# A change to a kernel

A Trainium2 kernel in raw Bass. Each change is traced through the code before it is run; then its result is given, and at the end why.

## The inputs

From the reference program:

~~~python
kernel_name = 'mk_sandwich_d1_jaxref_r8_681cf9'
_drawn_inputs = setup_inputs
def setup_inputs(seed: int=0):
    np.random.seed(seed)
    _w = jnp.asarray
    def _L0_attn_setup():
        import jax, jax.numpy as jnp
        import numpy as np
        H = 16
        NB = 64
        NH = 6
        key = jax.random.key(seed)
        k = jax.random.split(key, 6)
        E = 128
        B, S = (2, 256)
        return {'x': jax.random.normal(k[0], (B, S, E), jnp.float32), 'Wq': jax.random.normal(k[1], (E, E), jnp.float32) * E ** (-0.5), 'bq': jax.random.normal(k[2], (E,), jnp.float32) * 0.02, 'Wv': jax.random.normal(k[3], (E, E), jnp.float32) * E ** (-0.5), 'bv': jax.random.normal(k[4], (E,), jnp.float32) * 0.02, 'hyperplanes': jax.random.normal(k[5], (E // H + 1, NH), jnp.float32)}
    _L0_attn_in = _L0_attn_setup()
    def _L0_ffn_setup():
        import jax, jax.numpy as jnp
        import numpy as np
        D_IN, D_HID = (128, 512)
        def _ternary(key, shape):
            return jax.random.randint(key, shape, -1, 2).astype(jnp.float32)
        def _tlin(x, w, s):
            return jnp.einsum('bsi,oi->bso', x, w) * s
        key = jax.random.key(seed)
        ks = jax.random.split(key, 12)
        inv = lambda fan: 1.0 / np.sqrt(fan).astype(np.float32)
        return {'x': jax.random.normal(ks[0], (4, 256, D_IN), dtype=jnp.float32), 'w1_w': _ternary(ks[1], (D_HID, D_IN)), 'w1_s': jax.random.uniform(ks[2], (D_HID,), dtype=jnp.float32) * inv(D_IN), 'w2_w': _ternary(ks[3], (D_HID, D_IN)), 'w2_s': jax.random.uniform(ks[4], (D_HID,), dtype=jnp.float32) * inv(D_IN), 'h1_w': _ternary(ks[5], (D_HID, D_HID)), 'h1_s': jax.random.uniform(ks[6], (D_HID,), dtype=jnp.float32) * inv(D_HID), 'h2_w': _ternary(ks[7], (D_HID, D_HID)), 'h2_s': jax.random.uniform(ks[8], (D_HID,), dtype=jnp.float32) * inv(D_HID), 'w3_w': _ternary(ks[9], (D_IN, D_HID)), 'w3_s': jax.random.uniform(ks[10], (D_IN,), dtype=jnp.float32) * inv(D_HID)}
    _L0_ffn_in = _L0_ffn_setup()
    _d = {'L0_attn_x': _L0_attn_in['x'], 'L0_attn_Wq': _L0_attn_in['Wq'], 'L0_attn_bq': _L0_attn_in['bq'], 'L0_attn_Wv': _L0_attn_in['Wv'], 'L0_attn_bv': _L0_attn_in['bv'], 'L0_attn_hyperplanes': _L0_attn_in['hyperplanes'], 'L0_ffn_w1_w': _L0_ffn_in['w1_w'], 'L0_ffn_w1_s': _L0_ffn_in['w1_s'], 'L0_ffn_w2_w': _L0_ffn_in['w2_w'], 'L0_ffn_w2_s': _L0_ffn_in['w2_s'], 'L0_ffn_h1_w': _L0_ffn_in['h1_w'], 'L0_ffn_h1_s': _L0_ffn_in['h1_s'], 'L0_ffn_h2_w': _L0_ffn_in['h2_w'], 'L0_ffn_h2_s': _L0_ffn_in['h2_s'], 'L0_ffn_w3_w': _L0_ffn_in['w3_w'], 'L0_ffn_w3_s': _L0_ffn_in['w3_s']}
    _x0 = _d['L0_attn_x']
    _d['L0_attn_x'] = jax.random.normal(jax.random.fold_in(jax.random.key(seed), 1), (16, 512, 128), dtype=_x0.dtype)
    del _x0
    return _d
def setup_inputs(seed=0):
    import zlib
    import numpy as np
    out = dict(_drawn_inputs(seed))
    spreads = {}
    factors = {'L0_attn_bv': 3.199}
    for name, (base, spread) in spreads.items():
        noise = np.random.default_rng([zlib.crc32(name.encode()), seed]).standard_normal(out[name].shape)
        drawn = base * np.exp(spread * noise) if base else spread * noise
        out[name] = jnp.asarray(drawn.astype(out[name].dtype))
    for name, factor in factors.items():
        out[name] = (out[name] * factor).astype(out[name].dtype)
    return out
~~~

## The kernel

This version passes the check below. Parts that the changes do not touch are left out, as marked.

~~~python
from contextlib import ExitStack
import concourse.bass as bass
from concourse import mybir
FP32 = mybir.dt.float32
BF16 = mybir.dt.bfloat16
ALU = mybir.AluOpType
ACT = mybir.ActivationFunctionType
AXIS_X = mybir.AxisListType.X
P = 128
E = 128
H = 16
DH = E // H
NH = 6
BUCKETS = 2 ** NH
SEQ = 512
BATCH = 16
HID = 512
ST = SEQ // P
HT = HID // P
QUADS = H // 4
TILES = H * ST
QT = 4 * ST
PAIRS = QUADS // 2
HALF_W = 16
PAD_PITCH = (H // 2) * 32 + HALF_W
ROW_BANK = 1
PARTS = 3
ROTATED = 2 * PARTS - 1
KROWS = PARTS * PARTS * DH
VW = 32
ROW_RUNS = 3
RUN = 172
RUN_PITCH = 174
PADDED = ROW_RUNS * RUN
ROW_PITCH = ROW_RUNS * RUN_PITCH
EPS = 1e-5
CONSTS = 5
EXP_LOG_TABLE = "natural_log_exp_and_others"
GATE_SLOTS = (44, 45, 49, 50)
UP_SLOTS = (46, 48, 51, 52)
FIRST_HIDDEN_SLOTS = (56, 56, 58, 61, 62, 63, 64, 65, 65, 67, 67, 72, 73, 73, 75, 75)
SECOND_HIDDEN_SLOTS = (77, 78, 79, 80, 80, 83, 83, 88, 88, 89, 90, 91, 92, 95, 98, 98)
SILU_SLOTS = (42, 48)
MULTIPLY_SLOTS = (48, 48, 52, 52)
OUTPUT_SLOTS = (100, 101, 104, 104)
FIRST_GELU_SLOTS = (64, 70)
SECOND_GELU_SLOTS = (86, 96)
F_BANKS = 3
GATE_BANKS = (1, 2, 2, 0)
UP_BANKS = (0, 1, 1, 2)
FIRST_HIDDEN_BANKS = (0, 1, 2, 0)
SECOND_HIDDEN_BANKS = (1, 2, 0, 1)
OUTPUT_BANK = 2
PV_LAGS = (36, 36, 38, 38)
COPY_LAG = 35
TRANSPOSE_LAG = 40
DIVIDE_LAGS = (39, 40)
X_STATS_SLOT = 3
LATE_X_STATS_SLOT = 33
X_MOMENTS_SLOT = 24
LATE_X_MOMENTS_SLOT = 37
X_PREPARE_SLOT = 26
LATE_X_PREPARE_SLOT = 38
X_NORM_SLOT = 49
XNT_COPY_SLOT = 53
XNT_SLOT = 57
Q_COPY_SLOT = 57
Q_SLOT = 59
Q_HIGH_SLOT = 56
V_SLOT = 32
V_ADD_SLOT = 32
Q_REST_SLOT = 62
PROJ_SLOT = 25
BITS_SLOT = 26
Q_MIDDLE_SLOT = 57
BCOL_SLOT = 28
BCOL_COPY_SLOT = 28
Q_LOW_SLOT = 63
ROW_SLOT = 37
ROW_COPY_SLOT = 34
ATT_STATS_SLOT = 24
ATT_MOMENTS_SLOT = 25
ATT_PREPARE_SLOT = 27
ATT_BIAS_SLOT = 29
ATT_NORM_SLOT = 31
RESIDUAL_SLOT = 32
# ... lines 87 to 90 left out
YNT_SLOT = 41
YNT_COPY_SLOT = 38
FFN_SLOT = 38
END_SUM_SLOT = 42
END_PREPARE_SLOT = 49
END_NORM_SLOT = 55
Y2_SLOT = 62
SUB_SLOT = 13
EXP_SLOTS = (13, 13, 14, 16)
S_BANKS = 4
FIRST_ROWS = 2
RING = 48
GROUP = 2
GROUPS = H // GROUP
GT = GROUP * ST
STORE_SLOT = 4
LOAD_SLOT = 6
Q_STORE_SLOT = 34
FIRST_XNT_SLOT = 15
FIRST_Q_STORE_SLOT = 30
X_LOAD_SLOT = 1
ROW_STORE_SLOT = 41
STACK_SLOT = 6
FFN_LOAD_SLOT = 24
FFN_LOAD_STEP = 3
X_RES_SLOT = 44
OUT_SLOT = 63
def sandwich_kernel(nc, x, wqT, bq, wvT, bv, hyper_blocks, hyper_bias, w1T, w2T, h1T, h2T, scales, w3T, w3_s, out):
    ctx = ExitStack()
    with ctx:
        def sb(name, shape, dt=FP32):
            return ctx.enter_context(nc.sbuf_tensor(name, shape, dt))
        def bank(name):
            return ctx.enter_context(nc.psum_tensor(name, [P, SEQ], FP32))
        def sem(name):
            return ctx.enter_context(nc.semaphore(name))
        q_scratch = nc.dram_tensor("q_scratch", [BATCH, ROTATED * DH, H * SEQ], BF16, kind="Internal").ap()
        bucket_scratch = nc.dram_tensor("bucket_scratch", [BATCH, H * ROW_PITCH], BF16, kind="Internal").ap()
        max_scratch = nc.dram_tensor("max_scratch", [BATCH, H, SEQ], FP32, kind="Internal").ap()
        wq_sb = sb("wq_sb", [P, E])
        wv_sb = sb("wv_sb", [P, E])
        bq_sb = sb("bq_sb", [P, 1])
        bv_sb = sb("bv_sb", [P, ST * E])
        hyper_sb = sb("hyper_sb", [P, NH * H])
        hbias_sb = sb("hbias_sb", [NH * H, 1])
        weights_sb = sb("weights_sb", [NH * H, H])
        weights16 = sb("weights16", [NH * H, H], BF16)
        weights_wide = sb("weights_wide", [NH * H, FIRST_ROWS, P], BF16)
        w1_sb = sb("w1_sb", [P, HID])
        w2_sb = sb("w2_sb", [P, HID])
        h1_sb = sb("h1_sb", [P, HT, HID])
        h2_sb = sb("h2_sb", [P, HT, HID])
        w3_sb = sb("w3_sb", [P, HT, E])
# ... lines 144 to 156 left out
        bitsT = sb("bitsT", [NH * H, SEQ], BF16)
        brow16 = sb("brow16", [H, ROW_RUNS, RUN_PITCH], BF16)
        stat_stack = sb("stat_stack", [P, 2, 4, SEQ], BF16)
        mov_stack = sb("mov_stack", [P, 2, 4, SEQ], BF16)
        brow = sb("brow", [P, 2, 4, ROW_RUNS, RUN_PITCH], BF16)
        bcol = sb("bcol", [P, 2, ST, H])
        coeff = sb("coeff", [P, 3, PADDED], BF16)
        logits = sb("logits", [P, RING, SEQ])
        rowmax = sb("rowmax", [P, 2, P // ST])
        rowmax_T = sb("rowmax_T", [P, 2, P // ST])
        max_row = sb("max_row", [P, 2, GROUP, SEQ])
        v_pad = sb("v_pad", [P, 2, 2 * ST, PAD_PITCH])
        oT = sb("oT", [P, SEQ])
        rden = sb("rden", [P, ST, 8])
        spare = sb("spare", [P, 1])
        eps = sb("eps", [P, 1])
        att = sb("att", [P, ST, E])
        x_res = sb("x_res", [P, ST, E])
        att_stats = sb("att_stats", [P, ST, 6])
        att_mv = sb("att_mv", [P, ST, 2])
        att_log = sb("att_log", [P, ST])
        att_rstd = sb("att_rstd", [P, ST])
        att_bias = sb("att_bias", [P, ST])
        y1_log = sb("y1_log", [P, ST])
        y1_rstd = sb("y1_rstd", [P, ST])
        y1 = sb("y1", [P, 2, ST, E])
        end_square = sb("end_square", [P, 2, E])
        end_sum = sb("end_sum", [P, ST])
        end_log = sb("end_log", [P, ST])
        end_rstd = sb("end_rstd", [P, ST])
        ynT = sb("ynT", [P, SEQ])
        hid_a = sb("hid_a", [P, HT, SEQ])
        hid_b = sb("hid_b", [P, HT, SEQ])
        centre = hid_b[:, 0, 0:P]
        ffn = sb("ffn", [P, ST, E])
        s_bank = [bank(f"s_bank{n}") for n in range(S_BANKS)]
        f_bank = [bank(f"f_bank{n}") for n in range(F_BANKS)]
        aux_bank = bank("aux_bank")
        projection_in = sem("projection_in")
        ffn_in = sem("ffn_in")
        stacks_clear = sem("stacks_clear")
# ... lines 198 to 212 left out
        q_done = sem("q_done")
        v_psum = sem("v_psum")
        v_added = sem("v_added")
        proj_psum = sem("proj_psum")
        weights_built = sem("weights_built")
        weights_made = sem("weights_made")
        bits_done = sem("bits_done")
        bcol_done = sem("bcol_done")
        bcol_psum = sem("bcol_psum")
        brow_psum = sem("brow_psum")
        brow_done = sem("brow_done")
        q_part_steps = sem("q_part_steps")
        q_written = sem("q_written")
# ... lines 226 to 228 left out
        first_rows_clear = sem("first_rows_clear")
        first_rows_done = sem("first_rows_done")
        rows_loaded = [sem(f"rows_loaded{n}") for n in range(2)]
        scores_psum = sem("scores_psum")
        coeff_done = sem("coeff_done")
        logits_done = sem("logits_done")
        rowmax_clear = sem("rowmax_clear")
        rowmax_T_done = sem("rowmax_T_done")
        maxima_stored = sem("maxima_stored")
        maxima_loaded = [sem(f"maxima_loaded{n}") for n in range(2)]
        below_max_done = sem("below_max_done")
        probs_done = sem("probs_done")
        pv_psum = sem("pv_psum")
        oT_done = sem("oT_done")
        o_psum = sem("o_psum")
        rden_done = sem("rden_done")
        att_done = sem("att_done")
        x_res_loaded = sem("x_res_loaded")
        att_stats_done = sem("att_stats_done")
        att_mv_done = sem("att_mv_done")
        att_log_done = sem("att_log_done")
        att_rstd_done = sem("att_rstd_done")
        att_bias_done = sem("att_bias_done")
        normed_done = sem("normed_done")
        y1_done = sem("y1_done")
        y1_log_done = sem("y1_log_done")
        y1_rstd_done = sem("y1_rstd_done")
        end_square_done = sem("end_square_done")
        end_log_done = sem("end_log_done")
# ... lines 258 to 269 left out
        h2_done = sem("h2_done")
# ... lines 271 to 275 left out
        y2_done = sem("y2_done")
        out_stored = sem("out_stored")
        PROJECTION_DMAS = 6
        FFN_DMAS = 13
        STACK_DMAS = 2 * PARTS
        Q_DMAS = 2
        MAXIMA_DMAS = P // 32
        x_view = x.rearrange("b (s p) e -> b p s e", p=P)
        out_view = out.rearrange("b (s p) e -> b p s e", p=P)
        def tile_bank(k):
            return s_bank[k % S_BANKS]
        def ring(b, k):
            return (b * TILES + k) % RING
# ... lines 289 to 295 left out
        def projection_bank(p, n):
            return aux_bank if begun(p) else f_bank[n]
        def quads_at(i, k, lag, attend, feed):
            quad, slot = divmod(k - lag, QT)
            if slot == 0 and quad >= 0 and attend:
                return [(i, quad)]
            if slot == 0 and quad < 0 and feed:
                return [(i - 1, quad + QUADS)]
            return []
        def pairs_at(i, k, lag, attend, feed):
            return [(b, quad // 2) for b, quad in quads_at(i, k, lag, attend, feed) if quad % 2]
        def row_bank(p):
            return f_bank[ROW_BANK] if begun(p) else f_bank[2]
        def query_at(i, k, query):
            steps = []
            if query and not (i == -1 and k >= XNT_SLOT):
                steps.append((i + 2, k))
            if i == 0 and FIRST_XNT_SLOT <= k < FIRST_XNT_SLOT + TILES - XNT_SLOT:
                steps.append((1, k - FIRST_XNT_SLOT + XNT_SLOT))
            return steps
        def x_slot(p, steady, late):
            return late if isinstance(p, int) and p == 2 else steady
        def begun(b):
            return not isinstance(b, int) or b > 0
        def stages(eng, iteration):
            iteration(-2, query=True, project=False, attend=False, feed=False, finish=False)
            iteration(-1, query=True, project=True, attend=False, feed=False, finish=False)
            iteration(0, query=True, project=True, attend=True, feed=False, finish=False)
            iteration(1, query=True, project=True, attend=True, feed=True, finish=False)
            for i in range(2, BATCH - 2):
                iteration(i, query=True, project=True, attend=True, feed=True, finish=True)
            iteration(BATCH - 2, query=False, project=True, attend=True, feed=True, finish=True)
            iteration(BATCH - 1, query=False, project=False, attend=True, feed=True, finish=True)
            iteration(BATCH, query=False, project=False, attend=False, feed=True, finish=True)
            iteration(BATCH + 1, query=False, project=False, attend=False, feed=False, finish=True)
        block = ctx.enter_context(nc.Block())
        @block.sync
        def _(sp):
# ... lines 334 to 352 left out
            def load_parts(b, quad):
                slot = quad % 2
                cols = slice(quad * 4 * SEQ, (quad + 1) * 4 * SEQ)
                for i in range(PARTS):
                    rows = slice(i * PARTS * DH, (i + 1) * PARTS * DH)
                    sp.dma_start(mov_stack[rows, slot].rearrange("p h n -> p (h n)"),
                                 q_scratch[b][0:PARTS * DH, cols]).then_inc(stack_loaded[slot], 16)
                    if not begun(b) and quad == 0:
                        continue
                    sp.dma_start(stat_stack[rows, slot].rearrange("p h n -> p (h n)"),
                                 q_scratch[b][i * DH:(i + PARTS) * DH, cols]).then_inc(stack_loaded[slot], 16)
            def load_rows(b, quad):
                slot = quad % 2
                skip = FIRST_ROWS if not begun(b) and quad == 0 else 0
                pitched = slice((quad * 4 + skip) * ROW_PITCH, (quad + 1) * 4 * ROW_PITCH)
                sp.dma_start(brow[:, slot, skip:4].rearrange("p h r n -> p (h r n)"),
                             bucket_scratch[b:b + 1, pitched].broadcast_to([P, (4 - skip) * ROW_PITCH])
                             ).then_inc(rows_loaded[slot], 16)
            def store_query(p):
                sp.wait_ge(q_part_steps, 4 * (p + 1))
                for parts, row in ((PARTS, 0), (PARTS - 1, PARTS * DH)):
                    sp.dma_start(q_scratch[p][row:row + parts * DH, :].rearrange("(c d) (h n) -> (d h) c n", d=DH, h=H),
                                 q_parts[:, 0:parts, :]).then_inc(q_written, 16)
            def store_row(p):
                sp.wait_ge(brow_done, p + 1)
                sp.dma_start(bucket_scratch[p].rearrange("(h n) -> h n", h=H),
                             brow16[:].rearrange("h r n -> h (r n)")).then_inc(row_written, 16)
            def load_stacks(b, quad):
                load_parts(b, quad)
                load_rows(b, quad)
            def store_maxima(b, m):
                sp.wait_ge(rowmax_T_done, b * GROUPS + m + 1)
                for n in range(MAXIMA_DMAS):
                    sp.dma_start(max_scratch[b, m * GROUP:(m + 1) * GROUP].rearrange("h (t s) -> (h t) s", t=ST)[:, 32 * n:32 * (n + 1)],
                                 rowmax_T[32 * n:32 * n + GT, m % 2, :]).then_inc(maxima_stored, 16)
            def load_maxima(b, m):
                sp.wait_ge(maxima_stored, 16 * MAXIMA_DMAS * (b * GROUPS + m + 1))
                if b * GROUPS + m >= 2:
                    sp.wait_ge(below_max_done, b * GROUPS + m - 1)
                sp.dma_start(max_row[:, m % 2].rearrange("p h n -> p (h n)"),
                             max_scratch[b:b + 1, m * GROUP:(m + 1) * GROUP].rearrange("a h n -> a (h n)").broadcast_to([P, GROUP * SEQ])
                             ).then_inc(maxima_loaded[m % 2], 16)
            def store_output(g):
                sp.wait_ge(y2_done, g + 1)
                sp.dma_start(out_view[g], ffn[:]).then_inc(out_stored, 16)
            def iteration(i, query, project, attend, feed, finish):
                p, b, f, g = i + 1, i, i - 1, i - 2
                for k in range(TILES):
# ... lines 401 to 404 left out
                    if attend and k % QT == STACK_SLOT and k // QT + 1 < QUADS and (begun(b) or k >= QT):
                        quad = k // QT + 1
                        if begun(b) or quad > 1:
                            sp.wait_ge(logits_done, b * TILES + (quad - 1) * QT)
                        load_stacks(b, quad)
                    if project and k == (FIRST_Q_STORE_SLOT if i == 0 else Q_STORE_SLOT):
                        store_query(p)
                    if query and project and k == (FIRST_Q_STORE_SLOT - 2 if i == 0 else X_LOAD_SLOT):
                        sp.wait_ge(xnT_psum, p + 1)
                        sp.dma_start(x_in[:], x_view[p + 1]).then_inc(x_loaded, 16)
                    if attend and not feed and k >= FFN_LOAD_SLOT and (k - FFN_LOAD_SLOT) % FFN_LOAD_STEP == 0:
# ... lines 416 to 441 left out
        def _(pe):
# ... lines 443 to 481 left out
            def query_step(p, k, attend):
                if k == XNT_SLOT:
# ... lines 484 to 488 left out
                    for t in range(ST):
                        last = nc.tensor.transpose(aux_bank[:, t * P:(t + 1) * P], x_in[:, t, :], ident[:])
                    last.then_inc(xnT_psum, 1)
                if k == Q_SLOT:
                    pe.wait_ge(xnT_done, p + 1)
                    if not begun(p):
                        pe.wait_ge(projection_centred, 2)
                    nc.tensor.matmul(aux_bank[:], wq_sb[:], xnT[:], start=True, stop=True).then_inc(q_psum, 1)
            def project_step(p, k, attend):
                if k == PROJ_SLOT:
# ... lines 499 to 503 left out
                    nc.tensor.matmul(projection_bank(p, 0)[0:NH * H, :], hyper_sb[:], qT[:], start=True,
                                     stop=True).then_inc(proj_psum, 1)
                if k == BCOL_SLOT:
                    pe.wait_ge(weights_made, 1)
                    pe.wait_ge(bits_done, p + 1)
                    for t in range(ST):
                        last = nc.tensor.matmul(projection_bank(p, 0)[:, t * H:(t + 1) * H], bitsT[:, t * P:(t + 1) * P],
                                                weights16[:], start=True, stop=True)
                    last.then_inc(bcol_psum, 1)
                if k == V_SLOT:
                    if begun(p):
                        pe.wait_ge(bcol_done, p + 1)
                    for t in range(ST):
                        last = nc.tensor.matmul(projection_bank(p, 1)[:, t * P:(t + 1) * P], xnT[:, t * P:(t + 1) * P], wv_sb[:],
                                                start=True, stop=True)
                    last.then_inc(v_psum, 1)
                if k == ROW_SLOT:
                    if p > 2:
                        pe.wait_ge(h2_done, (p - 2) * HT)
                    if not attend:
                        pe.wait_ge(weights_made, 2)
                    else:
                        pe.wait_ge(bits_done, p + 1)
                    nc.tensor.matmul(row_bank(p)[0:H, :], weights16[:], bitsT[:], start=True,
                                     stop=True).then_inc(brow_psum, 1)
                    if not begun(p):
                        for h in range(FIRST_ROWS):
                            nc.tensor.matmul(s_bank[S_BANKS - FIRST_ROWS + h][:], weights_wide[:, h, :], bitsT[:],
                                             start=True, stop=True).then_inc(first_rows_psum, 1)
            def ffn_step(f, slot, finish):
                if slot == YNT_SLOT:
                    pe.wait_ge(yn_done, f + 1)
                    for t in range(ST):
                        last = nc.tensor.transpose(f_bank[0][:, t * P:(t + 1) * P], x_res[:, t, :], ident[:])
                    last.then_inc(ynT_psum, 1)
                for j in range(HT):
                    col = slice(j * P, (j + 1) * P)
# ... lines 541 to 604 left out
            def iteration(i, query, project, attend, feed, finish):
                if feed and not finish:
                    pe.wait_ge(ffn_in, 16 * FFN_DMAS)
                    pe.wait_ge(brow_done, i + 1)
                    for n, weights in enumerate((w1_sb, w2_sb)):
                        nc.tensor.matmul(f_bank[n][:], centre, weights[:], start=True,
                                         stop=True).then_inc(ffn_centred_psum, 1)
                for k in range(TILES):
                    if attend:
                        scores(i, k)
                    for j in range(ST):
                        for b, quad in quads_at(i, k, PV_LAGS[j], attend, feed):
                            weigh_values(b, quad, j, query, project)
                    for b, pair in pairs_at(i, k, TRANSPOSE_LAG, attend, feed):
                        transpose_output(b, pair)
                    for p, slot in query_at(i, k, query):
                        query_step(p, slot, p > 1)
                    if project:
                        project_step(i + 1, k, attend)
                    if finish:
                        ffn_step(i - 2, k + TILES, finish)
                    if feed:
                        ffn_step(i - 1, k, finish)
            stages(pe, iteration)
        @block.vector
        def _(dve):
            nc.vector.memset(rowmax[:], 0.0).then_inc(rowmax_clear, 1)
            nc.vector.memset(brow16[:], 0.0).then_inc(stacks_clear, 1)
            nc.vector.memset(brow[:, 0, 0:FIRST_ROWS, SEQ // RUN, SEQ % RUN:RUN], 0.0).then_inc(first_rows_clear, 1)
            nc.vector.memset(stat_stack[:], 0.0).then_inc(stacks_clear, 1)
            nc.vector.memset(mov_stack[:], 0.0).then_inc(stacks_clear, 1)
            def coefficients(b, k):
                h, t = divmod(k, ST)
                nc.vector.tensor_scalar(coeff[:, k % 3, :].rearrange("p (r n) -> p r n", r=ROW_RUNS),
                                        brow[:, h // 4 % 2, h % 4, :, 0:RUN], bcol[:, b % 2, t, h:h + 1],
                                        float(BUCKETS - 2), ALU.is_equal, ALU.add).then_inc(coeff_done, 1)
            def transpose_maxima(b, m):
                dve.wait_ge(logits_done, b * TILES + (m + 1) * GT)
                if b * GROUPS + m >= 2:
                    dve.wait_ge(maxima_stored, 16 * MAXIMA_DMAS * (b * GROUPS + m - 1))
                nc.vector.transpose(rowmax_T[:, m % 2, :], rowmax[:, m % 2, :]).then_inc(rowmax_T_done, 1)
            def first_rows():
                whole = SEQ // RUN
                for h in range(FIRST_ROWS):
                    spread = s_bank[S_BANKS - FIRST_ROWS + h]
                    dve.wait_ge(first_rows_psum, h + 1)
                    nc.vector.tensor_copy(brow[:, 0, h, 0:whole, 0:RUN],
                                          spread[:, 0:whole * RUN].rearrange("p (r n) -> p r n", r=whole))
                    nc.vector.tensor_copy(brow[:, 0, h, whole, 0:SEQ - whole * RUN],
                                          spread[:, whole * RUN:SEQ]).then_inc(first_rows_done, 1)
                dve.wait_ge(first_rows_clear, 1)
                dve.wait_ge(first_rows_done, FIRST_ROWS)
            def attend_tile(b, k):
                n = b * TILES + k
                dve.wait_ge(scores_psum, n + 1)
                dve.wait_ge(coeff_done, n + 1)
                if n == 0:
                    dve.wait_ge(rowmax_clear, 1)
                if k % ST == 0 and n >= RING:
                    dve.wait_ge(pv_psum, (n - RING) // QT + 1)
                if k % GT == 0 and n >= 2 * GT:
                    dve.wait_ge(rowmax_T_done, n // GT - 1)
                if k + 1 < TILES:
                    if not begun(b) and k + 1 == FIRST_ROWS * ST:
                        dve.wait_ge(rows_loaded[0], 16)
                    if (k + 1) % QT == 0:
                        quad = (k + 1) // QT
                        dve.wait_ge(rows_loaded[quad % 2], 16 * (2 * b + quad // 2 + 1))
                    coefficients(b, k + 1)
                else:
                    nc.vector.memset(spare[:], 1.0)
                if k % GT == 0 and n:
                    transpose_maxima(*divmod(n // GT - 1, GROUPS))
                nc.vector.tensor_tensor_reduce(
                    out=logits[:, ring(b, k), :], in0=tile_bank(k)[:], in1=coeff[:, k % 3, 0:SEQ], scale=float(E) ** -0.5,
                    scalar=-3.0e38, op0=ALU.mult, op1=ALU.max,
                    accum_out=rowmax[:, k // GT % 2, k % GT:k % GT + 1]).then_inc(logits_done, 1)
            def moments(src, stats, mv, stats_done, mv_done, step, n):
                if step == 0:
                    for t in range(ST):
                        last = nc.vector.bn_stats(stats[:, t, :], src[:, t, :])
                    last.then_inc(stats_done, 1)
                else:
                    dve.wait_ge(stats_done, n)
                    for t in range(ST):
                        last = nc.vector.bn_aggr(mv[:, t, :], stats[:, t, :])
                    last.then_inc(mv_done, 1)
            def output_step(b, pair, step):
                o8 = aux_bank[:].rearrange("p (t h w) -> p t h w", t=ST, w=HALF_W)
                if step == 0:
                    dve.wait_ge(o_psum, b * PAIRS + pair + 1)
                    nc.vector.reciprocal(rden[:].unsqueeze(3), o8[:, :, :, DH:DH + 1]).then_inc(rden_done, 1)
                else:
                    dve.wait_ge(rden_done, b * PAIRS + pair + 1)
                    if pair == 0 and b:
                        dve.wait_ge(normed_done, b)
                    nc.vector.tensor_tensor(
                        att[:, :, pair * 8 * DH:(pair + 1) * 8 * DH].rearrange("p t (h d) -> p t h d", d=DH),
                        o8[:, :, :, 0:DH], rden[:].unsqueeze(3).broadcast_to([P, ST, 8, DH]),
                        ALU.mult).then_inc(att_done, 1)
# ... lines 705 to 741 left out
            def feed_step(f, k):
                if k == ATT_STATS_SLOT:
                    dve.wait_ge(att_done, PAIRS * (f + 1))
                    moments(att, att_stats, att_mv, att_stats_done, att_mv_done, 0, 2 * f + 1)
                if k == ATT_MOMENTS_SLOT:
                    moments(att, att_stats, att_mv, att_stats_done, att_mv_done, 1, 2 * f + 1)
                if k == ATT_BIAS_SLOT:
                    dve.wait_ge(att_rstd_done, f + 1)
                    nc.vector.scalar_tensor_tensor(out=att_bias[:], in0=att_mv[:, :, 0], scalar=-1.0, in1=att_rstd[:],
                                                   op0=ALU.mult, op1=ALU.mult).then_inc(att_bias_done, 1)
                if k == RESIDUAL_SLOT:
                    dve.wait_ge(normed_done, f + 1)
                    dve.wait_ge(x_res_loaded, 16 * (f + 1))
                    if f >= 2:
                        dve.wait_ge(y2_done, f - 1)
                    nc.vector.tensor_tensor(y1[:, f % 2], f_bank[OUTPUT_BANK][:].rearrange("p (t e) -> p t e", t=ST), x_res[:],
                                            ALU.add).then_inc(y1_done, 1)
                if k == Y1_STATS_SLOT:
                    dve.wait_ge(y1_done, f + 1)
                    moments(y1[:, f % 2], att_stats, att_mv, att_stats_done, att_mv_done, 0, 2 * f + 2)
                if k == Y1_MOMENTS_SLOT:
                    moments(y1[:, f % 2], att_stats, att_mv, att_stats_done, att_mv_done, 1, 2 * f + 2)
                for j, slot in enumerate(MULTIPLY_SLOTS):
                    if k == slot:
                        dve.wait_ge(w2_psum, f * HT + j + 1)
                        dve.wait_ge(gate_done, f * HT + j + 1)
                        nc.vector.scalar_tensor_tensor(
                            out=hid_a[:, j, :], in0=f_bank[UP_BANKS[j]][:], scalar=scales_sb[:, 1, j:j + 1],
                            in1=hid_a[:, j, :], op0=ALU.mult, op1=ALU.mult).then_inc(h0_done, 1)
            def iteration(i, query, project, attend, feed, finish):
                if feed and not finish:
                    dve.wait_ge(ffn_in, 16 * FFN_DMAS)
                    dve.wait_ge(w3_scaled, 1)
                    nc.vector.reduce_sum(w3_mean[:], w3_sb[:], AXIS_X).then_inc(w3_mean_done, 1)
                    dve.wait_ge(w3_mean_done, 1)
                    nc.vector.tensor_scalar_mul(w3_shift[:], w3_mean[:], -1.0 / E).then_inc(w3_mean_done, 1)
                if attend:
                    if begun(i):
# ... lines 780 to 783 left out
                    if begun(i):
                        dve.wait_ge(logits_done, i * TILES)
                    coefficients(i, 0)
                for k in range(TILES):
                    if attend:
                        attend_tile(i, k)
                    if feed and not attend and k == 0:
                        transpose_maxima(i - 1, GROUPS - 1)
                    for step in (0, 1):
                        for b, pair in pairs_at(i, k, DIVIDE_LAGS[step], attend, feed):
                            output_step(b, pair, step)
                    if project:
                        project_step(i + 1, k)
                    for p, slot in query_at(i, k, query):
                        query_step(p, slot)
                    if feed:
                        feed_step(i - 1, k)
                if query and not project:
                    dve.wait_ge(weights_built, NH + 1)
                    nc.vector.tensor_copy(weights16[:], weights_sb[:]).then_inc(weights_made, 1)
                    nc.vector.tensor_copy(weights_wide[:], weights_sb[:, 0:FIRST_ROWS].unsqueeze(2).broadcast_to(
                        [NH * H, FIRST_ROWS, P])).then_inc(weights_made, 1)
            stages(dve, iteration)
        @block.gpsimd
        def _(pool):
            nc.gpsimd.memset(ident[:], 0.0).then_inc(consts_made, 1)
            nc.gpsimd.memset(centre, -1.0 / E).then_inc(consts_made, 1)
            nc.gpsimd.memset(eps[:], EPS).then_inc(consts_made, 1)
            pool.wait_ge(consts_made, 3)
            nc.gpsimd.affine_select(out=ident[:], in_=ident[:], compare_op=ALU.not_equal, fill=1.0, base=0,
                                    pattern=[[-1, P]], channel_multiplier=1).then_inc(consts_made, 1)
            nc.gpsimd.affine_select(out=centre, in_=centre, compare_op=ALU.not_equal, fill=1.0 - 1.0 / E, base=0,
                                    pattern=[[-1, P]], channel_multiplier=1).then_inc(consts_made, 1)
            def subtract(b, m):
                pool.wait_ge(maxima_loaded[m % 2], 16 * (b * GROUPS // 2 + m // 2 + 1))
                pool.wait_ge(logits_done, b * TILES + (m + 1) * GT)
                first = ring(b, m * GT)
                tiles = logits[:, first:first + GT, :].rearrange("p (h t) n -> p h t n", h=GROUP)
                nc.gpsimd.tensor_tensor(tiles, max_row[:, m % 2].unsqueeze(2).broadcast_to([P, GROUP, ST, SEQ]), tiles,
                                        ALU.subtract).then_inc(below_max_done, 1)
            def iteration(i, query, project, attend, feed, finish):
                p, b, f, g = i + 1, i, i - 1, i - 2
                if feed and not finish:
                    pool.wait_ge(ffn_in, 16 * FFN_DMAS)
                    nc.gpsimd.tensor_tensor(w3_sb[:], w3_sb[:], w3s_sb[:].unsqueeze(1).broadcast_to([P, HT, E]),
                                            ALU.mult).then_inc(w3_scaled, 1)
                    pool.wait_ge(w3_mean_done, 2)
                    nc.gpsimd.tensor_tensor(w3_sb[:], w3_sb[:], w3_shift[:].unsqueeze(2).broadcast_to([P, HT, E]),
                                            ALU.add).then_inc(w3_ready, 1)
                for k in range(TILES):
                    for n, m in groups_at(i, k, SUB_SLOT, attend, feed):
                        subtract(n, m)
                    if finish and k == Y2_SLOT:
                        pool.wait_ge(end_normed_done, g + 1)
                        nc.gpsimd.tensor_tensor(ffn[:], ffn[:], y1[:, g % 2], ALU.add).then_inc(y2_done, 1)
                if query and not project:
                    nc.gpsimd.memset(v_pad[:], 0.0).then_inc(v_pad_clear, 1)
                    pool.wait_ge(v_pad_clear, 1)
                    ones = v_pad[:, :, :, 0:PAD_PITCH - HALF_W].rearrange("p b r (h w) -> p (b r) h w", w=VW)[:, :, :, DH:DH + 1]
                    nc.gpsimd.memset(ones, 1.0).then_inc(v_pad_clear, 1)
                    nc.gpsimd.memset(weights_sb[:], 0.0).then_inc(weights_built, 1)
                    for n in range(NH):
                        pool.wait_ge(weights_built, n + 1)
                        nc.gpsimd.affine_select(out=weights_sb[:], in_=weights_sb[:], compare_op=ALU.not_equal,
                                                fill=float(2 ** n), base=-H * n, pattern=[[-1, H]],
                                                channel_multiplier=1).then_inc(weights_built, 1)
            stages(pool, iteration)
        @block.scalar
        def _(act):
# ... lines 853 to 863 left out
            def rstd(var, scale, log, out_, ready, count, log_done, done, n):
                act.wait_ge(ready, count)
                nc.scalar.activation(log[:], var, ACT.Ln, bias=eps[:], scale=scale).then_inc(log_done, 1)
                act.wait_ge(log_done, n)
                nc.scalar.activation(out_[:], log[:], ACT.Exp, scale=-0.5).then_inc(done, 1)
# ... lines 869 to 900 left out
            def project_step(p, k):
                if k == BCOL_COPY_SLOT:
                    act.wait_ge(bcol_psum, p + 1)
                    if p > 1:
                        act.wait_ge(coeff_done, (p - 1) * TILES)
                    nc.scalar.copy(bcol[:, p % 2],
                                   projection_bank(p, 0)[:, 0:ST * H].rearrange("p (t h) -> p t h", t=ST)).then_inc(bcol_done, 1)
                if k == ROW_COPY_SLOT:
# ... lines 909 to 916 left out
                    nc.scalar.copy(brow16[:, whole, 0:SEQ - whole * RUN],
                                   row_bank(p)[0:H, whole * RUN:SEQ]).then_inc(brow_done, 1)
                    if not begun(p):
                        act.wait_ge(q_written, 16 * Q_DMAS)
                        act.wait_ge(stacks_clear, 3)
                        for n in range(PARTS):
                            act.dma_start(stat_stack[n * PARTS * DH:(n + 1) * PARTS * DH, 0].rearrange("p h n -> p (h n)"),
                                          q_scratch[p][n * DH:(n + PARTS) * DH, 0:4 * SEQ]).then_inc(stack_loaded[0], 16)
            def ffn_step(f, slot):
                if slot == ATT_PREPARE_SLOT:
                    rstd(att_mv[:, :, 1], 1.0, att_log, att_rstd, att_mv_done, 2 * f + 1, att_log_done, att_rstd_done, f + 1)
                if slot == Y1_PREPARE_SLOT:
                    rstd(att_mv[:, :, 1], 1.0, y1_log, y1_rstd, att_mv_done, 2 * f + 2, y1_log_done, y1_rstd_done, f + 1)
                if slot == FFN_SLOT + TILES:
                    act.wait_ge(w3_psum, f + 1)
                    if f:
                        act.wait_ge(out_stored, 16 * f)
                    nc.scalar.copy(ffn[:], f_bank[OUTPUT_BANK][:].rearrange("p (t e) -> p t e", t=ST)).then_inc(ffn_done, 1)
                if slot == END_SUM_SLOT + TILES:
                    act.wait_ge(ffn_done, f + 1)
                    for t in range(ST):
                        if f or t > 1:
                            act.wait_ge(end_square_done, f * ST + t - 1)
                        nc.scalar.activation(end_square[:, t % 2], ffn[:, t, :], ACT.Square,
                                             accum_out=end_sum[:, t:t + 1]).then_inc(end_square_done, 1)
                if slot == END_PREPARE_SLOT + TILES:
                    rstd(end_sum[:], 1.0 / E, end_log, end_rstd, end_square_done, (f + 1) * ST, end_log_done, end_rstd_done,
                         f + 1)
                if slot == ATT_NORM_SLOT:
                    if f:
                        act.wait_ge(h2_done, (f - 1) * HT + 2)
                    act.wait_ge(att_bias_done, f + 1)
                    for t in range(ST):
                        last = nc.scalar.activation(f_bank[OUTPUT_BANK][:, t * E:(t + 1) * E], att[:, t, :], ACT.Identity,
                                                    bias=att_bias[:, t:t + 1], scale=att_rstd[:, t:t + 1])
                    last.then_inc(normed_done, 1)
                if slot == Y1_NORM_SLOT:
                    scale_rows(x_res, y1[:, f % 2], y1_rstd, y1_rstd_done, f + 1, yn_done)
                if slot == END_NORM_SLOT + TILES:
                    scale_rows(ffn, ffn, end_rstd, end_rstd_done, f + 1, end_normed_done)
                if slot == YNT_COPY_SLOT:
                    act.wait_ge(ynT_psum, f + 1)
                    nc.scalar.copy(ynT[:], f_bank[0][:]).then_inc(ynT_done, 1)
                for pair in range(2):
                    if slot == SILU_SLOTS[pair]:
                        act.wait_ge(w1_psum, f * HT + 2 * pair + 2)
                        for j in (2 * pair, 2 * pair + 1):
                            nc.scalar.activation(hid_a[:, j, :], f_bank[GATE_BANKS[j]][:], ACT.Silu,
                                                 scale=scales_sb[:, 0, j:j + 1]).then_inc(gate_done, 1)
                        nc.scalar.preload_act_table_set(EXP_LOG_TABLE)
                    if slot == FIRST_GELU_SLOTS[pair]:
                        act.wait_ge(h1_psum, f * HT + 2 * pair + 2)
                        for j in (2 * pair, 2 * pair + 1):
                            nc.scalar.activation(hid_b[:, j, :], f_bank[FIRST_HIDDEN_BANKS[j]][:], ACT.Gelu,
                                                 scale=scales_sb[:, 2, j:j + 1]).then_inc(h1_done, 1)
                        nc.scalar.preload_act_table_set(EXP_LOG_TABLE)
                    if slot == SECOND_GELU_SLOTS[pair]:
                        act.wait_ge(h2_psum, f * HT + 2 * pair + 2)
                        for j in (2 * pair, 2 * pair + 1):
                            nc.scalar.activation(hid_a[:, j, :], f_bank[SECOND_HIDDEN_BANKS[j]][:], ACT.Gelu,
                                                 scale=scales_sb[:, 3, j:j + 1]).then_inc(h2_done, 1)
                        nc.scalar.preload_act_table_set(EXP_LOG_TABLE)
# ... lines 979 to 999 left out
def kernel(L0_attn_x, L0_attn_Wq, L0_attn_bq, L0_attn_Wv, L0_attn_bv, L0_attn_hyperplanes, L0_ffn_w1_w, L0_ffn_w1_s,
# ... lines 1001 to 1012 left out
    bias = np.zeros((NH, H), planes.dtype)
# ... lines 1014 to 1018 left out
    arrays = {
        "x": flat(L0_attn_x), "wqT": wq, "bq": bq, "wvT": flat(wv.T), "bv": flat(np.tile(bv, ST)),
# ... lines 1021 to 1026 left out
    args = {n: nc.dram_tensor(f"in_{n}", a.shape, mybir.dt.from_np(a.dtype), kind="ExternalInput").ap()
            for n, a in arrays.items()}
    out = nc.dram_tensor("out", (BATCH, SEQ, E), FP32, kind="ExternalOutput").ap()
# ... lines 1030 to 1033 left out
~~~

## The check

Each version is built for the chip and then run in the instruction-level simulator with its race detector on. The run must end, and the outputs must be finite and agree with the reference within bounds. A version can fail by a data race, a semaphore race, a deadlock, NaN or inf, wrong values, a read of memory that it has not written, or a refusal by the build. The simulator fills memory that was never written with NaN and refuses most reads of bytes that still belong to an earlier tile.

## Change 1, to the kernel above

~~~diff
--- before.py
+++ after.py
@@ -134,7 +134,7 @@
         hyper_sb = sb("hyper_sb", [P, NH * H])
         hbias_sb = sb("hbias_sb", [NH * H, 1])
         weights_sb = sb("weights_sb", [NH * H, H])
-        weights16 = sb("weights16", [NH * H, H], BF16)
+        weights16 = sb("weights16", [NH * H, P], BF16)
         weights_wide = sb("weights_wide", [NH * H, FIRST_ROWS, P], BF16)
         w1_sb = sb("w1_sb", [P, HID])
         w2_sb = sb("w2_sb", [P, HID])
@@ -162,8 +162,7 @@
         bcol = sb("bcol", [P, 2, ST, H])
         coeff = sb("coeff", [P, 3, PADDED], BF16)
         logits = sb("logits", [P, RING, SEQ])
-        rowmax = sb("rowmax", [P, 2, P // ST])
-        rowmax_T = sb("rowmax_T", [P, 2, P // ST])
+        rowmax = sb("rowmax", [P, 2, GT])
         max_row = sb("max_row", [P, 2, GROUP, SEQ])
         v_pad = sb("v_pad", [P, 2, 2 * ST, PAD_PITCH])
         oT = sb("oT", [P, SEQ])
@@ -180,7 +179,6 @@
         y1_log = sb("y1_log", [P, ST])
         y1_rstd = sb("y1_rstd", [P, ST])
         y1 = sb("y1", [P, 2, ST, E])
-        end_square = sb("end_square", [P, 2, E])
         end_sum = sb("end_sum", [P, ST])
         end_log = sb("end_log", [P, ST])
         end_rstd = sb("end_rstd", [P, ST])
@@ -188,6 +186,7 @@
         hid_a = sb("hid_a", [P, HT, SEQ])
         hid_b = sb("hid_b", [P, HT, SEQ])
         centre = hid_b[:, 0, 0:P]
+        end_square = hid_b[:, HT - 1, 0:2 * E].rearrange("p (n e) -> p n e", n=2)
         ffn = sb("ffn", [P, ST, E])
         s_bank = [bank(f"s_bank{n}") for n in range(S_BANKS)]
         f_bank = [bank(f"f_bank{n}") for n in range(F_BANKS)]
@@ -216,6 +215,7 @@
         proj_psum = sem("proj_psum")
         weights_built = sem("weights_built")
         weights_made = sem("weights_made")
+        weights_clear = sem("weights_clear")
         bits_done = sem("bits_done")
         bcol_done = sem("bcol_done")
         bcol_psum = sem("bcol_psum")
@@ -232,8 +232,6 @@
         scores_psum = sem("scores_psum")
         coeff_done = sem("coeff_done")
         logits_done = sem("logits_done")
-        rowmax_clear = sem("rowmax_clear")
-        rowmax_T_done = sem("rowmax_T_done")
         maxima_stored = sem("maxima_stored")
         maxima_loaded = [sem(f"maxima_loaded{n}") for n in range(2)]
         below_max_done = sem("below_max_done")
@@ -248,6 +246,7 @@
         att_mv_done = sem("att_mv_done")
         att_log_done = sem("att_log_done")
         att_rstd_done = sem("att_rstd_done")
+        att_scale_done = sem("att_scale_done")
         att_bias_done = sem("att_bias_done")
         normed_done = sem("normed_done")
         y1_done = sem("y1_done")
@@ -279,7 +278,6 @@
         FFN_DMAS = 13
         STACK_DMAS = 2 * PARTS
         Q_DMAS = 2
-        MAXIMA_DMAS = P // 32
         x_view = x.rearrange("b (s p) e -> b p s e", p=P)
         out_view = out.rearrange("b (s p) e -> b p s e", p=P)
         def tile_bank(k):
@@ -304,6 +302,8 @@
             return []
         def pairs_at(i, k, lag, attend, feed):
             return [(b, quad // 2) for b, quad in quads_at(i, k, lag, attend, feed) if quad % 2]
+        def normed_bank(f):
+            return f_bank[OUTPUT_BANK]
         def row_bank(p):
             return f_bank[ROW_BANK] if begun(p) else f_bank[2]
         def query_at(i, k, query):
@@ -381,12 +381,11 @@
                 load_parts(b, quad)
                 load_rows(b, quad)
             def store_maxima(b, m):
-                sp.wait_ge(rowmax_T_done, b * GROUPS + m + 1)
-                for n in range(MAXIMA_DMAS):
-                    sp.dma_start(max_scratch[b, m * GROUP:(m + 1) * GROUP].rearrange("h (t s) -> (h t) s", t=ST)[:, 32 * n:32 * (n + 1)],
-                                 rowmax_T[32 * n:32 * n + GT, m % 2, :]).then_inc(maxima_stored, 16)
+                sp.wait_ge(logits_done, b * TILES + (m + 1) * GT)
+                sp.dma_start(max_scratch[b, m * GROUP:(m + 1) * GROUP].rearrange("h (t s) -> s (h t)", t=ST),
+                             rowmax[:, m % 2, :], allow_slow_non_contiguous=True).then_inc(maxima_stored, 16)
             def load_maxima(b, m):
-                sp.wait_ge(maxima_stored, 16 * MAXIMA_DMAS * (b * GROUPS + m + 1))
+                sp.wait_ge(maxima_stored, 16 * (b * GROUPS + m + 1))
                 if b * GROUPS + m >= 2:
                     sp.wait_ge(below_max_done, b * GROUPS + m - 1)
                 sp.dma_start(max_row[:, m % 2].rearrange("p h n -> p (h n)"),
@@ -508,7 +507,7 @@
                     pe.wait_ge(bits_done, p + 1)
                     for t in range(ST):
                         last = nc.tensor.matmul(projection_bank(p, 0)[:, t * H:(t + 1) * H], bitsT[:, t * P:(t + 1) * P],
-                                                weights16[:], start=True, stop=True)
+                                                weights16[:, 0:H], start=True, stop=True)
                     last.then_inc(bcol_psum, 1)
                 if k == V_SLOT:
                     if begun(p):
@@ -524,7 +523,7 @@
                         pe.wait_ge(weights_made, 2)
                     else:
                         pe.wait_ge(bits_done, p + 1)
-                    nc.tensor.matmul(row_bank(p)[0:H, :], weights16[:], bitsT[:], start=True,
+                    nc.tensor.matmul(row_bank(p)[:], weights16[:], bitsT[:], start=True,
                                      stop=True).then_inc(brow_psum, 1)
                     if not begun(p):
                         for h in range(FIRST_ROWS):
@@ -628,7 +627,6 @@
             stages(pe, iteration)
         @block.vector
         def _(dve):
-            nc.vector.memset(rowmax[:], 0.0).then_inc(rowmax_clear, 1)
             nc.vector.memset(brow16[:], 0.0).then_inc(stacks_clear, 1)
             nc.vector.memset(brow[:, 0, 0:FIRST_ROWS, SEQ // RUN, SEQ % RUN:RUN], 0.0).then_inc(first_rows_clear, 1)
             nc.vector.memset(stat_stack[:], 0.0).then_inc(stacks_clear, 1)
@@ -638,11 +636,6 @@
                 nc.vector.tensor_scalar(coeff[:, k % 3, :].rearrange("p (r n) -> p r n", r=ROW_RUNS),
                                         brow[:, h // 4 % 2, h % 4, :, 0:RUN], bcol[:, b % 2, t, h:h + 1],
                                         float(BUCKETS - 2), ALU.is_equal, ALU.add).then_inc(coeff_done, 1)
-            def transpose_maxima(b, m):
-                dve.wait_ge(logits_done, b * TILES + (m + 1) * GT)
-                if b * GROUPS + m >= 2:
-                    dve.wait_ge(maxima_stored, 16 * MAXIMA_DMAS * (b * GROUPS + m - 1))
-                nc.vector.transpose(rowmax_T[:, m % 2, :], rowmax[:, m % 2, :]).then_inc(rowmax_T_done, 1)
             def first_rows():
                 whole = SEQ // RUN
                 for h in range(FIRST_ROWS):
@@ -658,12 +651,10 @@
                 n = b * TILES + k
                 dve.wait_ge(scores_psum, n + 1)
                 dve.wait_ge(coeff_done, n + 1)
-                if n == 0:
-                    dve.wait_ge(rowmax_clear, 1)
                 if k % ST == 0 and n >= RING:
                     dve.wait_ge(pv_psum, (n - RING) // QT + 1)
                 if k % GT == 0 and n >= 2 * GT:
-                    dve.wait_ge(rowmax_T_done, n // GT - 1)
+                    dve.wait_ge(maxima_stored, 16 * (n // GT - 1))
                 if k + 1 < TILES:
                     if not begun(b) and k + 1 == FIRST_ROWS * ST:
                         dve.wait_ge(rows_loaded[0], 16)
@@ -673,8 +664,6 @@
                     coefficients(b, k + 1)
                 else:
                     nc.vector.memset(spare[:], 1.0)
-                if k % GT == 0 and n:
-                    transpose_maxima(*divmod(n // GT - 1, GROUPS))
                 nc.vector.tensor_tensor_reduce(
                     out=logits[:, ring(b, k), :], in0=tile_bank(k)[:], in1=coeff[:, k % 3, 0:SEQ], scale=float(E) ** -0.5,
                     scalar=-3.0e38, op0=ALU.mult, op1=ALU.max,
@@ -747,14 +736,14 @@
                     moments(att, att_stats, att_mv, att_stats_done, att_mv_done, 1, 2 * f + 1)
                 if k == ATT_BIAS_SLOT:
                     dve.wait_ge(att_rstd_done, f + 1)
-                    nc.vector.scalar_tensor_tensor(out=att_bias[:], in0=att_mv[:, :, 0], scalar=-1.0, in1=att_rstd[:],
+                    nc.vector.scalar_tensor_tensor(out=att_bias[:], in0=att_mv[:, :, 0], scalar=-1.0, in1=normed_bank(f)[:, 0:ST],
                                                    op0=ALU.mult, op1=ALU.mult).then_inc(att_bias_done, 1)
                 if k == RESIDUAL_SLOT:
                     dve.wait_ge(normed_done, f + 1)
                     dve.wait_ge(x_res_loaded, 16 * (f + 1))
                     if f >= 2:
                         dve.wait_ge(y2_done, f - 1)
-                    nc.vector.tensor_tensor(y1[:, f % 2], f_bank[OUTPUT_BANK][:].rearrange("p (t e) -> p t e", t=ST), x_res[:],
+                    nc.vector.tensor_tensor(y1[:, f % 2], normed_bank(f)[:].rearrange("p (t e) -> p t e", t=ST), x_res[:],
                                             ALU.add).then_inc(y1_done, 1)
                 if k == Y1_STATS_SLOT:
                     dve.wait_ge(y1_done, f + 1)
@@ -787,8 +776,6 @@
                 for k in range(TILES):
                     if attend:
                         attend_tile(i, k)
-                    if feed and not attend and k == 0:
-                        transpose_maxima(i - 1, GROUPS - 1)
                     for step in (0, 1):
                         for b, pair in pairs_at(i, k, DIVIDE_LAGS[step], attend, feed):
                             output_step(b, pair, step)
@@ -800,7 +787,9 @@
                         feed_step(i - 1, k)
                 if query and not project:
                     dve.wait_ge(weights_built, NH + 1)
-                    nc.vector.tensor_copy(weights16[:], weights_sb[:]).then_inc(weights_made, 1)
+                    nc.vector.memset(weights16[:], 0.0).then_inc(weights_clear, 1)
+                    dve.wait_ge(weights_clear, 1)
+                    nc.vector.tensor_copy(weights16[:, 0:H], weights_sb[:]).then_inc(weights_made, 1)
                     nc.vector.tensor_copy(weights_wide[:], weights_sb[:, 0:FIRST_ROWS].unsqueeze(2).broadcast_to(
                         [NH * H, FIRST_ROWS, P])).then_inc(weights_made, 1)
             stages(dve, iteration)
@@ -922,9 +911,17 @@
                         for n in range(PARTS):
                             act.dma_start(stat_stack[n * PARTS * DH:(n + 1) * PARTS * DH, 0].rearrange("p h n -> p (h n)"),
                                           q_scratch[p][n * DH:(n + PARTS) * DH, 0:4 * SEQ]).then_inc(stack_loaded[0], 16)
+            def att_scale(f):
+                if f:
+                    act.wait_ge(h2_done, (f - 1) * HT + 2)
+                act.wait_ge(att_mv_done, 2 * f + 1)
+                nc.scalar.activation(att_log[:], att_mv[:, :, 1], ACT.Ln, bias=eps[:]).then_inc(att_log_done, 1)
+                act.wait_ge(att_log_done, f + 1)
+                nc.scalar.activation(normed_bank(f)[:, 0:ST], att_log[:], ACT.Exp, scale=-0.5).then_inc(att_rstd_done, 1)
+                nc.scalar.activation(att_rstd[:], att_log[:], ACT.Exp, scale=-0.5).then_inc(att_scale_done, 1)
             def ffn_step(f, slot):
                 if slot == ATT_PREPARE_SLOT:
-                    rstd(att_mv[:, :, 1], 1.0, att_log, att_rstd, att_mv_done, 2 * f + 1, att_log_done, att_rstd_done, f + 1)
+                    att_scale(f)
                 if slot == Y1_PREPARE_SLOT:
                     rstd(att_mv[:, :, 1], 1.0, y1_log, y1_rstd, att_mv_done, 2 * f + 2, y1_log_done, y1_rstd_done, f + 1)
                 if slot == FFN_SLOT + TILES:
@@ -943,11 +940,10 @@
                     rstd(end_sum[:], 1.0 / E, end_log, end_rstd, end_square_done, (f + 1) * ST, end_log_done, end_rstd_done,
                          f + 1)
                 if slot == ATT_NORM_SLOT:
-                    if f:
-                        act.wait_ge(h2_done, (f - 1) * HT + 2)
+                    act.wait_ge(att_scale_done, f + 1)
                     act.wait_ge(att_bias_done, f + 1)
                     for t in range(ST):
-                        last = nc.scalar.activation(f_bank[OUTPUT_BANK][:, t * E:(t + 1) * E], att[:, t, :], ACT.Identity,
+                        last = nc.scalar.activation(normed_bank(f)[:, t * E:(t + 1) * E], att[:, t, :], ACT.Identity,
                                                     bias=att_bias[:, t:t + 1], scale=att_rstd[:, t:t + 1])
                     last.then_inc(normed_done, 1)
                 if slot == Y1_NORM_SLOT:
~~~

### Trace

1. Hunks in order.
- `weights16` becomes [96, 128] BF16. `rowmax` becomes [128, 2, 8], and `rowmax_T` goes.
- `end_square` loses its buffer and becomes a view of `hid_b[:, 3, 0:256]`.
- `weights_clear` and `att_scale_done` are added. `rowmax_clear`, `rowmax_T_done` and `MAXIMA_DMAS` go. `normed_bank(f)` is `f_bank[2]`.
- `store_maxima` is one strided DMA from `rowmax`, and the counts become 16 per group.
- The bcol matmul takes `weights16[:, 0:H]`. The row matmul writes all 128 partitions of `row_bank(p)`.
- The vector engine loses the memset and the transpose, and waits on `maxima_stored` itself.
- `att_bias` reads its rstd from PSUM. The residual reads the same bank as before.
- `weights16` is cleared, then filled.
- `att_scale` replaces `rstd` for the attention norm, writing one copy to PSUM and one to SBUF. The `h2_done` wait moves there from slot 31.

2. Space. `weights16` grows by 224 bytes per partition. `rowmax` shrinks from 256 to 64, `rowmax_T` frees 256 and `end_square` frees 1024. SBUF use falls.

3. Is `weights16` fully written before its readers? The memset increments `weights_clear`, `dve.wait_ge(weights_clear, 1)` orders the copy into columns 0..15, and that copy raises `weights_made`. BCOL waits for `weights_made` 1. The first ROW, with p=0 and no attend, waits for 2. Columns 16..127 are zero, so rows 16..127 of the bank get zeros and rows 0..15 are as before. M=128 and N=512 fit one bank.

4. Does the taller row output overwrite live data?
- p=0 goes to `f_bank[2]` and later p to `f_bank[1]`. For p=5 (i=4) the wait is `h2_done` 12, which is every second GELU of f=2. That covers j=0 and j=3, the users of bank 1.
- For p=1 and p=2, full-height readers of this bank already overlapped partitions 0..15, so an instruction that had to precede the small output is the same one that must precede the tall output. The readers of the centring result are in lines left out, so this rests on such a read covering the low partitions; `f_bank[n][:]` is written at full height.
- Nothing reads rows 16..127. ACT copies `row_bank(p)[0:H, ...]`.

5. Maxima layout. Tile k of a group writes column `k % GT`, and k = 4·head + t, so the column is 4h + t. The destination `h (t s) -> s (h t)` has steps s=1, t=128 and h=512, so (h t) merges into step 128, count 8, giving [128, 8] on both sides. Value [s, 4h+t] lands at h·512 + t·128 + s, the query order that `max_row` expects. All eight columns are written before `logits_done` reaches (m+1)·8, so losing the zero fill leaves no unwritten byte. The run is 1024 four-byte elements over 16 engines, far under 65,535 descriptors each. The keyword `allow_slow_non_contiguous` is a builder matter that the printed lines cannot settle.

6. Is `rowmax` overwritten while the DMA reads it? Flat group G starts at n=8G and reuses the half of group G-2. At n=16 the wait is 16·(2-1)=16, the store of group 0. At n=80 it is 144, nine stores, groups 0..8, and G-2=8. At the last group, G=127, it is 16·126, groups 0..125. Each count is exact.

7. Can partial increments of two stores fill that count? The Trainium skill's DMA page warns of two transfers in flight on one semaphore. On the sync queue, `load_maxima` for a group waits for `16 * (b * GROUPS + m + 1)`. With store slot 4 and load slot 6 in an eight-tile period, that wait comes before the next store is issued, so only one store is in flight. `groups_at` is left out, but both calls take its lag form. The count is unambiguous.

8. Does the direct wait deadlock?
- The vector engine at tile 8G needs the store of G-2, which needs `logits_done` 8(G-1), already passed. Sync must reach that store. Taking the later possible placement, it sits at position 8G-4.
- Before it on the queue: the `x_in` load at 1 (28 for i=0) needs PE's transposes of the previous iteration (for i=0, at slot 15); the query store at 34 (30 for i=0) needs steps of the previous iteration (for i=0, steps ending at slot 21); the row store at 41 needs PE slot 37; the stack load at 6+16j needs `logits_done` of an earlier quad; the output store at 63 needs the pool at 62 and ACT at 55.
- `load_maxima` needs a subtraction two groups back. None needs a vector tile past 8G. The omitted sync lines 401 to 404 and 416 onward cannot be traced.

9. Removed vector waits. The transpose also waited for `logits_done` at each group start. The `coefficients(i, 0)` call keeps its own `logits_done` wait, ring reuse keeps `pv_psum`, and the tile's own `coeff_done` wait remains. Row reloads are gated on the sync side. The last group no longer needs an iteration-16 transpose: its store waits directly for its logits.

10. `end_square` inside `hid_b[:, 3]`.
- For f, the first GELU writes it at iteration f+2, k=6. The second hidden matmuls read it at k=13..34. ACT squares at k=42.
- Is the PE read finished? ACT waited for `w3_psum` f+1 before copying `ffn`, and w3 depends on all `h2_done`, so all `h2_psum`. PE completes matmuls in program order. Closed.
- First trip, f=0, t=0 and 1 have no `end_square_done` wait, but the earlier GELU write is ordered through `h1_done`, PE and `w3_psum`.
- In the other direction, the next GELU write is at iteration f+3, k=6, after `rstd` waited for `end_square_done` (f+1)·4 at slot 49+64. Nothing reads the squares. `centre` lies in j=0, disjoint.

11. The PSUM rstd. ACT writes `f_bank[2][:, 0:4]` at slot 27.
- For f>0, the `h2_done` (f-1)·4+2 wait covers j=1, the only second-hidden user of bank 2; ACT ran that GELU at k=22, so the wait is satisfiable. Remaining hidden work uses banks 0 and 1, and w3 comes at k=36.
- For f=0, the centring matmuls use banks 0 and 1 only, and the row of p=0 was copied long before by ACT.
- The vector engine reads the bank after `att_rstd_done` f+1. It has one PSUM input, with `att_mv` in SBUF, so the rule on two PSUM inputs holds. ACT's next work is the SBUF Exp, outside the bank.
- Does ACT touch the bank during that read? The norm waits for `att_bias_done` f+1 first. The normalisation's SBUF scale is covered by `att_scale_done` f+1. Fp32 writes to PSUM are legal.

12. `att_mv` reuse. The y1 moments overwrite it after `normed_done`, which follows both Exps and the Ln. `att_log` has both readers behind `att_log_done`, and ACT waits for `att_scale_done` f+1, which covers both, before it next writes it.

13. Weighing. No step leaves an open fault. The riskiest new access is the ACT write of `end_square` over `hid_b[:, 3]`, closed by `act.wait_ge(w3_psum, f + 1)`; next is the early write of bank 2, closed by the moved `h2_done` wait and `att_bias_done`. The residue is the omitted sync lines and the DMA keyword. The forecast is a pass.

Verdict before the run: it passes the check (chance of passing: 85 in 100).

### Result

The version passed the check.

## Why change 1 passed

A near version was refused by the build:

~~~text
ValueError: Your last dimension for max_scratch ap.ap=[[1, 128], [128, 8]] isn't contiguous! This results in O(n) DMAs for 1 element each. Fix or silence with `dma_start(..., allow_slow_non_contiguous=True)` or `with nc.allow_non_contiguous_dma(reason=...)`, which add [1, 1] padding
  line 438, in _: stages(sp, iteration)
  line 323, in stages: iteration(0, query=True, project=True, attend=True, feed=False, finish=False)
  line 401, in iteration: store_maxima(n, m)
  line 385, in store_maxima: sp.dma_start(max_scratch[b, m * GROUP:(m + 1) * GROUP].rearrange("h (t s) -> s (h t)", t=ST),
~~~

From that version to this one:

~~~diff
--- before.py
+++ after.py
@@ -384,5 +384,5 @@
                 sp.wait_ge(logits_done, b * TILES + (m + 1) * GT)
                 sp.dma_start(max_scratch[b, m * GROUP:(m + 1) * GROUP].rearrange("h (t s) -> s (h t)", t=ST),
-                             rowmax[:, m % 2, :]).then_inc(maxima_stored, 16)
+                             rowmax[:, m % 2, :], allow_slow_non_contiguous=True).then_inc(maxima_stored, 16)
             def load_maxima(b, m):
                 sp.wait_ge(maxima_stored, 16 * (b * GROUPS + m + 1))
~~~

The place where it could most easily break is the new `store_maxima`. It writes `rowmax[:, m % 2, :]` to `max_scratch` through `rearrange("h (t s) -> s (h t)", t=ST)`. For s the step is 1 with count 128. The steps for h (512) and t (128) merge into step 128 with count 8. The last dimension therefore has step 128, and the near version's message prints this shape: `[[1, 128], [128, 8]] isn't contiguous`.

The near version differs only in lacking `allow_slow_non_contiguous=True`. Its builder raised the ValueError at that `sp.dma_start`, so no program was made. The keyword that the message itself offers lets the same transfer through. The rule comes from the message: in a raw Bass kernel like this one, a DMA's last dimension that is not contiguous is refused unless it is silenced. The Trainium skill's DMA page gives only the cost, one descriptor per element; here that is 128 × 8 = 1024 elements, far below 65,535 per engine.

The addresses are right. Column 4h + t lands at h·512 + t·128 + s, the order in which `load_maxima` reads. Reuse of a `rowmax` half is held by `dve.wait_ge(maxima_stored, 16 * (n // GT - 1))`: for flat group G it counts the stores of groups 0 to G−2.

The trace in hindsight. Steps 5 and 6 decided the case: the access pattern and the store counts.

Step 5 left the keyword open as something that "the printed lines cannot settle"; the two builds settle it, refused without it and accepted with it. Step 7 rested on the left-out `groups_at` and on the left-out sync calls for its claim of one store in flight. Step 8 could not see all sync lines; the pass settles its deadlock doubt. Step 10 rested on left-out PE lines for "w3 depends on all `h2_done`", and step 4 on unprinted readers of the centring result. The simulator reported no race there. A run on a chip: not run.

To carry over. When staged stores are replaced by one DMA with a transposed DRAM pattern, work out the step of the last dimension; if it is not contiguous, look for the builder's explicit opt-in. Then recount the completion semaphore that now guards reuse of the source buffer.
